# A change to a kernel

A Trainium2 kernel in Tile for eight cores. Each change is traced through the code before it is run; then its result is given, and at the end why.

## The inputs

From the reference program:

~~~python
kernel_name = 'mk_conv_preact_d2_conv_nchw512_6dc32e'
_drawn_inputs = setup_float32
def setup_float32(seed: int = 0):
    np.random.seed(seed)
    _w = jnp.asarray
    def _rec_inputs():
        import jax
        import jax.numpy as jnp
        _gk = jax.random.key(0)
        x = -9.26e-05 + 0.9999 * jax.random.normal(jax.random.fold_in(_gk, 1), (32, 512, 48, 48), jnp.float32)
        return x
    x = _rec_inputs()
    def _L0_conv_setup():
        import jax, jax.numpy as jnp
        import numpy as np
        K = 3
        M = 4
        key = jax.random.key(0)
        ks = jax.random.split(key, 10)
        N, C, H, W = (32, 512, 48, 48)
        Cm = C // M
        P = 512
        sc = 0.05
        x = jax.random.normal(ks[0], (N, C, H, W), jnp.float32)
        Wc = jax.random.normal(ks[1], (Cm, C), jnp.float32) * sc
        bc = jax.random.normal(ks[2], (Cm,), jnp.float32) * sc
        Wkk = jax.random.normal(ks[3], (K * K,), jnp.float32) * sc
        bkk = jax.random.normal(ks[4], (K * K,), jnp.float32) * sc
        Wck = jax.random.normal(ks[5], (Cm, 2), jnp.float32) * sc
        bck = jax.random.normal(ks[6], (Cm,), jnp.float32) * sc
        b_ad = jax.random.normal(ks[7], (Cm,), jnp.float32) * sc
        Wf = jax.random.normal(ks[8], (P, Cm), jnp.float32) * sc
        bf = jax.random.normal(ks[9], (P,), jnp.float32) * sc
        return {'x': x, 'Wc': Wc, 'bc': bc, 'Wkk': Wkk, 'bkk': bkk, 'Wck': Wck, 'bck': bck, 'b_ad': b_ad, 'Wf': Wf, 'bf': bf}
    _L0_conv_all = _L0_conv_setup()
    _L0_conv_in = {k: v for k, v in _L0_conv_all.items() if k in ('Wc', 'bc', 'Wkk', 'bkk', 'Wck', 'bck', 'b_ad', 'Wf', 'bf', )}
    del _L0_conv_all
    def _L1_conv_setup():
        import jax, jax.numpy as jnp
        import numpy as np
        key = jax.random.key(0)
        k1, k2 = jax.random.split(key)
        B, Cin, Cout, K, H, W = (32, 16, 16, 3, 256, 256)
        x = jax.random.normal(k1, (1, B * Cin, H, W), dtype=jnp.float32)
        kernels = jax.random.normal(k2, (B * Cout, Cin, K, K), dtype=jnp.float32)
        return {'x': x, 'kernels': kernels, 'batch_size': B}
    _L1_conv_all = _L1_conv_setup()
    _L1_conv_in = {k: v for k, v in _L1_conv_all.items() if k in ('kernels', )}
    del _L1_conv_all
    return {
        "x": x,
        "L0_conv_Wc": _L0_conv_in["Wc"],
        "L0_conv_bc": _L0_conv_in["bc"],
        "L0_conv_Wkk": _L0_conv_in["Wkk"],
        "L0_conv_bkk": _L0_conv_in["bkk"],
        "L0_conv_Wck": _L0_conv_in["Wck"],
        "L0_conv_bck": _L0_conv_in["bck"],
        "L0_conv_b_ad": _L0_conv_in["b_ad"],
        "L0_conv_Wf": _L0_conv_in["Wf"],
        "L0_conv_bf": _L0_conv_in["bf"],
        "L1_conv_kernels": _L1_conv_in["kernels"],
    }
def setup_float32(seed=0):
    import zlib
    import numpy as np
    out = dict(_drawn_inputs(seed))
    spreads = {}
    factors = {'L0_conv_bc': 8.0,
     'L0_conv_Wkk': 64.0,
     'L0_conv_bkk': 27.782,
     'L0_conv_b_ad': 44.279,
     'L0_conv_bf': 24.515}
    for name, (base, spread) in spreads.items():
        noise = np.random.default_rng([zlib.crc32(name.encode()), seed]).standard_normal(out[name].shape)
        drawn = base * np.exp(spread * noise) if base else spread * noise
        out[name] = jnp.asarray(drawn.astype(out[name].dtype))
    for name, factor in factors.items():
        out[name] = (out[name] * factor).astype(out[name].dtype)
    return out
def setup_inputs():
    return {k: jnp.asarray(v).astype(jnp.bfloat16) for k, v in setup_float32(0).items()}
~~~

## The kernel

This version passes the check below.

~~~python
import concourse.bass as bass
import concourse.tile as tile
from concourse import mybir
from concourse.libnrt import (
    PhysicalAddress,
    get_dma_mask_from_physical,
    logical_to_physical_core_id,
)
BF = mybir.dt.bfloat16
F32 = mybir.dt.float32
ALU = mybir.AluOpType
ACT = mybir.ActivationFunctionType
AX = mybir.AxisListType
ENG = mybir.EngineType
NS = 4
NB = 4
HW = 2304
CH = [(0, 10), (10, 10), (20, 10), (30, 10), (40, 8)]
TAPS = [(-1, -1), (-1, 0), (-1, 1), (0, -1), (0, 1), (1, -1), (1, 0), (1, 1), (0, 0)]
def input_shard_spec():
    return {"x": (("core_a", "core_b", "hbm"), None, None, None)}
def _select(nc, t, pattern, conds, base_val):
    nc.gpsimd.memset(t, base_val)
    for base, mult, steps in conds:
        nc.gpsimd.affine_select(t, t, [[s, n] for s, n in zip(steps, pattern)], ALU.is_ge, 0.0, base=base,
                                channel_multiplier=mult)
def kernel(tc, ins, outs):
    nc = tc.nc
    out = outs[0]
    x = ins["x"]
    from contextlib import ExitStack
    with ExitStack() as es:
        wp = es.enter_context(tc.sbuf_pool(name="wts", bufs=1))
        xp = es.enter_context(tc.sbuf_pool(name="xp", bufs=1))
        sp = es.enter_context(tc.sbuf_pool(name="work", bufs=1))
        st = es.enter_context(tc.sbuf_pool(name="stat", bufs=2))
        rp = es.enter_context(tc.sbuf_pool(name="recv", bufs=1))
        su = es.enter_context(tc.sbuf_pool(name="setup", bufs=1))
        psA = psL = es.enter_context(tc.psum_pool(name="psA", bufs=6))
        psS = es.enter_context(tc.psum_pool(name="psS", bufs=2))
        slots = [[rp.tile([128, HW], BF, name=f"slot{c}_{i}") for i in range(2)] for c in range(1, 8)]
        _compute(tc, nc, ins, x, wp, xp, sp, st, su, psA, psL, psS, out, slots)
def _compute(tc, nc, ins, x, wp, xp, sp, st, su, psA, psL, psS, out, slots, exchange=True):
        X = [[xp.tile([128, HW], BF, name=f"X{s}_{b}") for b in range(NB)] for s in range(NS)]
        def load(s):
            for b in range(NB):
                nc.sync.dma_start(X[s][b][:], x[s, b * 128:(b + 1) * 128].rearrange("c h w -> c (h w)"))
        lr = su.tile([1, 2, 9], BF, name="lr")
        wr = su.tile([1, 384], BF, name="wr")
        nc.scalar.dma_start(wr[:, 0:256], ins["L0_conv_Wck"].rearrange("o j -> (o j)").unsqueeze(0))
        nc.scalar.dma_start(lr[:, 0, :], ins["L0_conv_Wkk"][:].unsqueeze(0))
        nc.scalar.dma_start(lr[:, 1, :], ins["L0_conv_bkk"][:].unsqueeze(0))
        nc.scalar.dma_start(wr[:, 256:384], ins["L0_conv_bck"][:].unsqueeze(0))
        load(0)
        wc_sb = su.tile([128, 512], BF, name="wc_sb")
        nc.sync.dma_start(wc_sb[:], ins["L0_conv_Wc"][:, :])
        k_sb = su.tile([128, 4, 144], BF, name="k_sb")
        nc.sync.dma_start(k_sb[:], ins["L1_conv_kernels"].rearrange("(b p) i k l -> p b (i k l)", p=128))
        wf_sb = su.tile([128, 4, 128], BF, name="wf_sb")
        nc.sync.dma_start(wf_sb[:], ins["L0_conv_Wf"].rearrange("(b p) c -> p b c", p=128))
        vr = wp.tile([6, 128], BF, name="vr")
        nc.sync.dma_start(vr[0:1, :], ins["L0_conv_bc"][:].unsqueeze(0))
        nc.sync.dma_start(vr[1:2, :], ins["L0_conv_b_ad"][:].unsqueeze(0))
        nc.sync.dma_start(vr[2:6, :], ins["L0_conv_bf"].rearrange("(b p) -> b p", p=128))
        for s in range(1, NS):
            load(s)
        ones_f = wp.tile([128, 1], F32, name="ones_f")
        nc.vector.memset(ones_f[:], 1.0)
        warm = wp.tile([128, 1], F32, name="warm")
        nc.scalar.activation(warm[:], ones_f[:], ACT.Abs_reciprocal_sqrt)
        eps = wp.tile([128, 1], F32, name="eps")
        nc.vector.memset(eps[:], 1e-5)
        ones_r = wp.tile([1, 16], BF, name="ones_r")
        nc.vector.memset(ones_r[:], 1.0)
        identb = wp.tile([128, 128], BF, name="identb")
        G16 = wp.tile([128, 8, 16], F32, name="G16")
        Gn = wp.tile([128, 128], F32, name="Gn")
        bd = wp.tile([128, 4, 16], BF, name="bd")
        bd2 = su.tile([128, 4, 16], BF, name="bd2")
        s64 = wp.tile([128, 64], BF, name="s64")
        hm = wp.tile([128, 2], F32, name="hm")
        L = su.tile([1, 3, 9, 12], BF, name="L")
        W3 = su.tile([1, 3, 128], BF, name="W3")
        with tc.manual_schedule(engines={ENG.Pool}):
            _select(nc, identb[:], [128], [(0, 1, [-1]), (0, -1, [1])], 1.0)
            _select(nc, G16[:], [8, 16], [(0, 1, [-16, 0]), (15, -1, [16, 0])], 1.0 / 16.0)
            nc.gpsimd.memset(L[:], 0.0)
            nc.gpsimd.memset(L[:, 1].rearrange("p t k -> p (t k)")[:, 1:108:13], 1.0)
            nc.gpsimd.memset(L[:, 2, :, 11:12], 1.0)
            nc.gpsimd.tensor_copy(L[:, 0, :, 0:1], lr[:, 0, :].unsqueeze(2))
            nc.gpsimd.tensor_copy(L[:, 0, :, 10:11], lr[:, 1, :].unsqueeze(2))
            nc.gpsimd.tensor_copy(W3[:, 0:2, :], wr[:, 0:256].rearrange("p (o j) -> p j o", j=2))
            nc.gpsimd.tensor_copy(W3[:, 2, :], wr[:, 256:384])
            nc.gpsimd.tensor_scalar(bd2[:], G16[:, 4:8, :], 16.0, None, op0=ALU.mult)
            nc.gpsimd.tensor_scalar(bd[:], G16[:, 0:4, :], 16.0, None, op0=ALU.mult)
            nc.gpsimd.tensor_tensor(bd[:], bd[:], bd2[:], ALU.add)
            fpad = [wp.tile([128, 50, 50], BF, name=f"fpad{i}") for i in range(2)]
            nc.gpsimd.memset(fpad[0][:, 0:50:49, :], 0.0)
            nc.gpsimd.memset(fpad[0][:, 1:49, 0:50:49], 0.0)
            nc.gpsimd.tensor_tensor(s64[:], identb[:, 0:64], identb[:, 64:128], ALU.add)
            nc.gpsimd.tensor_scalar(Gn[:], G16[:].rearrange("p a b -> p (a b)"), 1.0 / 2304.0, None, op0=ALU.mult)
            _select(nc, hm[:], [2], [(0, 1, [-64]), (63, -1, [64])], 1.0)
            KE = su.tile([128, 4, 9, 4, 16], BF, name="KE")
            for b in range(NB):
                kv = k_sb[:, b, :].rearrange("p (i t) -> p t i", t=9)
                nc.gpsimd.tensor_copy(KE[:, b], kv.unsqueeze(2).broadcast_to([128, 9, 4, 16]))
            nc.gpsimd.memset(fpad[1][:, 0:50:49, :], 0.0)
            nc.gpsimd.memset(fpad[1][:, 1:49, 0:50:49], 0.0)
        gsT = [wp.tile([12, 128], BF, name=f"gsT{i}") for i in range(2)]
        for g in gsT:
            nc.vector.memset(g[:], 1.0)
        vf = wp.tile([128, 6], F32, name="vf")
        bc, bad, bf = vf[:, 0:1], vf[:, 1:2], vf[:, 2:6]
        WcT = wp.tile([128, 4, 128], BF, name="WcT")
        WfT = wp.tile([128, 4, 128], BF, name="WfT")
        R = wp.tile([12, 9, 128], BF, name="R")
        L1W = wp.tile([128, 4, 9, 64], BF, name="L1W")
        KS = wp.tile([128, 4, 64], F32, name="KS")
        KS2 = wp.tile([128, 4, 2, 64], BF, name="KS2")
        def setup_w(which):
            if which == 0:
                pv = psS.tile([128, 6], BF, name="pv", tag="S")
                nc.tensor.transpose(pv[:], vr[:], identb[0:6, 0:6])
                nc.vector.tensor_copy(vf[:], pv[:])
            src, dst = ((wc_sb[:].rearrange("p (b c) -> p b c", b=4), WcT), (wf_sb[:], WfT))[which]
            pt = psA.tile([128, 4, 128], BF, name="pt", tag="A")
            for b in range(NB):
                nc.tensor.transpose(pt[:, b, :], src[:, b, :], identb[:])
            nc.scalar.copy(dst[:], pt[:])
        prs = []
        def setup_r_mm():
            for t in range(3):
                pr = psL.tile([12, 3, 128], F32, name="pr", tag="A")
                for u in range(3):
                    for j in range(3):
                        nc.tensor.matmul(pr[:, u, :], L[:, j, 3 * t + u, :], W3[:, j, :], start=j == 0, stop=j == 2)
                prs.append(pr)
        def setup_r_ev():
            for t in range(3):
                nc.scalar.copy(R[:, 3 * t:3 * t + 3, :], prs[t][:])
        def keep_warm(n):
            pw = psA.tile([128, 512], F32, name="pw", tag="A")
            for _ in range(n):
                nc.tensor.matmul(pw[:, 0:128], identb[:], identb[:], start=True, stop=True)
        bdv = bd[:].rearrange("p g i -> p (g i)")
        order = [(dy + 1) * 3 + dx + 1 for (dy, dx) in TAPS]
        pas = {}
        def setup_l1_mm(b):
            pa = psL.tile([128, 8, 64], F32, name="pa", tag="A")
            pc = psS.tile([128, 64], F32, name="pc", tag="S")
            kv = KE[:, b].rearrange("p t g i -> p t (g i)")
            for t in range(9):
                for a in range(2):
                    dst = pc[64 * a:64 * a + 64, :] if t == 8 else pa[64 * a:64 * a + 64, t, :]
                    nc.tensor.matmul(dst, kv[:, order[t], :], identb[:, 64 * a:64 * a + 64], start=True, stop=True,
                                     tile_position=(0, 64 * a))
            pas[b] = (pa, pc)
        def setup_l1_ev(b):
            pa, pc = pas[b]
            nc.vector.tensor_tensor(L1W[:, b, 8, :], pc[:], bdv, ALU.mult)
            nc.vector.tensor_tensor(L1W[:, b, 0:8, :], pa[:], bdv.unsqueeze(1).broadcast_to([128, 8, 64]), ALU.mult)
            ks = KS[:, b, :]
            nc.gpsimd.tensor_tensor(ks, L1W[:, b, 0, :], L1W[:, b, 1, :], ALU.add)
            for t in range(2, 9):
                nc.gpsimd.tensor_tensor(ks, ks, L1W[:, b, t, :], ALU.add)
            for a in range(2):
                nc.gpsimd.tensor_scalar(KS2[:, b, a, :], ks, hm[:, a:a + 1], None, op0=ALU.mult)
        G16f = G16[:].rearrange("p a b -> p (a b)")
        class S:
            pass
        def stats0():
            c = S()
            c.sv = st.tile([128, 4, 12], F32, name="sv")
            nc.vector.memset(c.sv[:, :, 2:3], 0.0)
            pms = []
            pm4 = psS.tile([128, 4, 128], F32, name="pm0", tag="S")
            prev = []
            for b in range(NB):
                xt = X[0][b]
                jk = sp.tile([128, HW], BF, name="jk0", tag="xpad", bufs=4)
                nc.scalar.activation(jk[:], xt[:], ACT.Square, scale=1.0 / 48.0, accum_out=c.sv[:, b, 1:2])
                pm = pm4[:, b, :]
                for q in range(18):
                    nc.tensor.matmul(pm, identb[:], xt[:, q * 128:(q + 1) * 128], start=q == 0, stop=q == 17)
                pms.append(pm)
                ops = [op for _, op in maxops(c, xt, b)]
                ops[0]()
                if prev:
                    prev.pop(0)()
                ops[1]()
                if prev:
                    prev.pop(0)()
                    mean(c, pms[b - 1], b - 1)
                    prev.pop(0)()
                prev = ops[2:]
            prev.pop(0)()
            mean(c, pms[3], 3)
            prev.pop(0)()
            prev.pop(0)()
            return c
        def mean_mm(c, s, b):
            if b == 0:
                c.pm = psS.tile([128, 4, 128], F32, name="pm4", tag="S")
            for q in range(18):
                nc.tensor.matmul(c.pm[:, b, :], identb[:], X[s][b][:, q * 128:(q + 1) * 128], start=q == 0,
                                 stop=q == 17)
        def mean(c, pm, b):
            jk2 = sp.tile([128, 128], BF, name="jk2", tag="jk2")
            nc.vector.tensor_scalar(jk2[:], pm, 1.0 / 2304.0, 0.0, op0=ALU.mult, op1=ALU.add,
                                    accum_out=c.sv[:, b, 0:1])
        def maxops(c, xt, b):
            src = xt[:].rearrange("p (a r w) -> p a (r w)", a=3, r=16)
            mx = sp.tile([128, 3, 384], BF, name="mx", bufs=2)
            def first():
                nc.vector.tensor_tensor(mx[:], src[:, :, 0:384], src[:, :, 384:768], ALU.max)
            def half(n):
                return lambda: nc.vector.tensor_tensor(mx[:, :, 0:n], mx[:, :, 0:n], mx[:, :, n:2 * n], ALU.max)
            def last():
                nc.vector.tensor_reduce(c.sv[:, b, 3:12], mx[:, :, 0:48].rearrange("p a (c w) -> p a c w", c=3),
                                        axis=AX.X, op=ALU.max)
            return [(0.67, first), (0.4, half(192)), (0.3, half(96)), (0.2, half(48)), (0.25, last)]
        def stats_tasks(s):
            c = S()
            c.sv = st.tile([128, 4, 12], F32, name="sv")
            dve, act = [], []
            for b in range(NB):
                xt = X[s][b]
                for k in range(2):
                    def square(xt=xt, b=b, k=k):
                        jk = sp.tile([128, 1152], BF, name="jk", tag="jk")
                        nc.scalar.activation(jk[:], xt[:, k * 1152:(k + 1) * 1152], ACT.Square, scale=1.0 / 48.0,
                                             accum_out=c.sv[:, b, 1 + k:2 + k])
                    act.append((1.1, square))
                box = []
                def start(xt=xt, b=b, box=box):
                    box.extend(op for _, op in maxops(c, xt, b))
                    box[0]()
                dve.append((0.67, start))
                for i, us in ((1, 0.4), (2, 0.3), (3, 0.2), (4, 0.25)):
                    dve.append((us, lambda i=i, box=box: box[i]()))
            return c, dve, act
        def norm(s, c, between=None):
            pg = psS.tile([128, 4, 3], F32, name="pg", tag="S")
            nc.tensor.matmul(pg[:], G16f, c.sv[:, :, 0:3], start=True, stop=True)
            if between:
                between()
            gm = st.tile([128, 4, 3], F32, name="gm")
            c.cv = st.tile([128, 4, 10], BF, name="cv")
            nc.vector.tensor_copy(gm[:], pg[:])
            nv = st.tile([128, 4], F32, name="nv")
            nc.vector.tensor_tensor(nv[:], gm[:, :, 0], gm[:, :, 0], ALU.mult)
            nc.vector.tensor_tensor(gm[:, :, 1], gm[:, :, 1], gm[:, :, 2], ALU.add)
            nc.vector.tensor_tensor(c.cv[:, :, 0], c.sv[:, :, 0], gm[:, :, 0], ALU.subtract)
            nc.vector.tensor_tensor(nv[:], nv[:], gm[:, :, 1], ALU.subtract)
            rstd = st.tile([128, 4], F32, name="rstd")
            nc.scalar.activation(rstd[:], nv[:], ACT.Abs_reciprocal_sqrt, scale=-1.0, bias=eps[:])
            nc.vector.tensor_tensor(c.cv[:, :, 1:10], c.sv[:, :, 3:12], gm[:, :, 0:1].broadcast_to([128, 4, 9]),
                                    ALU.subtract)
            c.nmb = st.tile([128, 2, 4], BF, name="nmb")
            nc.vector.tensor_scalar(c.nmb[:, 0, :], gm[:, :, 0], -1.0, None, op0=ALU.mult)
            c.Wcs = st.tile([128, 4, 128], BF, name="Wcs")
            for b in range(NB):
                nc.vector.tensor_scalar(c.Wcs[:, b, :], WcT[:, b, :], rstd[:, b:b + 1], None, op0=ALU.mult)
            nc.vector.scalar_tensor_tensor(c.nmb[:, 1, :], gm[:, :, 0], -1.0, c.nmb[:, 0, :], ALU.mult, ALU.subtract)
        def fbias(s, c):
            pf = psS.tile([128, 1], F32, name="pf", tag="S")
            for b in range(NB):
                for k in range(2):
                    nc.tensor.matmul(pf[:], c.Wcs[:, b, :], c.nmb[:, k, b:b + 1], start=(b == 0 and k == 0),
                                     stop=(b == NB - 1 and k == 1))
            c.fb = st.tile([128, 1], F32, name="fb")
            nc.vector.tensor_tensor(c.fb[:], pf[:], bc, ALU.add)
        def pooled(s, c):
            gT = gsT[s % 2]
            pq = psS.tile([128, 132], F32, name="pq", tag="S")
            for b in range(NB):
                nc.tensor.matmul(pq[0:10, 0:128], c.cv[:, b, :], c.Wcs[:, b, :], start=b == 0, stop=False)
            nc.tensor.matmul(pq[0:10, 0:128], ones_r[0:1, 0:10], vr[0:1, :], start=False, stop=True)
            nc.scalar.activation(gT[0:10, :], pq[0:10, 0:128], ACT.Relu)
        def fconv_mm(s, c, ci):
            r0, nr = CH[ci]
            pA = psA.tile([128, nr, 48], F32, name="pA", tag="A")
            for b in range(NB):
                nc.tensor.matmul(pA[:], c.Wcs[:, b, :], X[s][b][:, r0 * 48:(r0 + nr) * 48], start=b == 0,
                                 stop=b == NB - 1)
            return pA
        def fconv_ev(s, c, ci, pA):
            r0, nr = CH[ci]
            nc.scalar.activation(fpad[s % 2][:, 1 + r0:1 + r0 + nr, 1:49], pA[:], ACT.Relu, bias=c.fb[:])
        def dynw(s, c, t):
            if t == 0:
                c.dW = st.tile([128, 9, 128], BF, name="dW", tag="dW", bufs=1)
            pd = psL.tile([128, 3, 128], F32, name="pd", tag="A")
            nc.tensor.matmul(pd[:], gsT[s % 2][:], R[:, 3 * t:3 * t + 3, :], start=True, stop=True)
            nc.vector.tensor_scalar(c.dW[:, 3 * t:3 * t + 3, :], pd[:], 0.0, None, op0=ALU.max)
        SQ = (((0, 20), (20, 10), (30, 10), (40, 8)), ((0, 20), (20, 28)))
        def f1(s, c, b, i):
            r0, nr = CH[i]
            pX = psL.tile([128, nr, 48], F32, name="pX", tag="A")
            nc.tensor.matmul(pX[:], WfT[:, b, :], c.y[:, r0:r0 + nr, :], start=True, stop=True)
            nc.vector.scalar_tensor_tensor(
                c.xpad[b][:, 1 + r0:1 + r0 + nr, 1:49], pX[:], bf[:, b:b + 1],
                X[s][b][:, r0 * 48:(r0 + nr) * 48].rearrange("p (r w) -> p r w", w=48),
                ALU.add, ALU.add, accum_out=c.s1[b][:, i:i + 1])
        def sq(s, c, b, j):
            r0, nr = SQ[b > 0][j]
            jk = sp.tile([128, nr, 48], BF, name="jk3", tag="jk")
            nc.scalar.activation(jk[:], c.xpad[b][:, 1 + r0:1 + r0 + nr, 1:49], ACT.Square,
                                 accum_out=c.s1[b][:, 5 + j:6 + j])
        def dyn_mm(s, c, i):
            r0, nr = CH[i]
            fp = fpad[s % 2]
            pA = psA.tile([128, nr, 48], F32, name="pY", tag="A")
            for t in range(9):
                dy, dx = t // 3, t % 3
                nc.tensor.matmul(pA[:], c.dW[:, t, :], fp[:, r0 + dy:r0 + dy + nr, dx:dx + 48], start=t == 0,
                                 stop=t == 8)
            nc.scalar.activation(c.y[:, r0:r0 + nr, :], pA[:], ACT.Identity, bias=bad)
        def norm1_a(s, c, b):
            s1 = c.s1[b]
            pg1 = psS.tile([128, 9], F32, name="pg1", tag="S")
            e = 5 + len(SQ[b > 0])
            nc.tensor.matmul(pg1[:, 0:e], Gn[:], s1[:, 0:e], start=True, stop=True)
            m1 = st.tile([128, 2], F32, name="m1")
            nc.vector.reduce_sum(m1[:, 0:1], pg1[:, 0:5], axis=AX.X)
            nc.vector.reduce_sum(m1[:, 1:2], pg1[:, 5:e], axis=AX.X)
            nv1 = st.tile([128, 1], F32, name="nv1")
            nc.vector.scalar_tensor_tensor(nv1[:], m1[:, 0:1], m1[:, 0:1], m1[:, 1:2], ALU.mult, ALU.subtract)
            r1 = st.tile([128, 1], F32, name="r1")
            nc.scalar.activation(r1[:], nv1[:], ACT.Abs_reciprocal_sqrt, scale=-1.0, bias=eps[:])
            xpad = c.xpad[b]
            nc.scalar.activation(xpad[:, 0:50:49, :], m1[:, 0:1].unsqueeze(2).broadcast_to([128, 2, 50]), ACT.Copy)
            nc.scalar.activation(xpad[:, 1:49, 0:50:49], m1[:, 0:1].unsqueeze(2).broadcast_to([128, 48, 2]), ACT.Copy)
            c.n1[b] = (m1, r1)
        def norm1_b(s, c, b):
            m1, r1 = c.n1[b]
            KW = st.tile([128, 9, 64], BF, name="KW")
            nc.vector.tensor_scalar(KW[:, 0:8, :], L1W[:, b, 0:8, :], r1[:], None, op0=ALU.mult)
            nc.vector.scalar_tensor_tensor(KW[:, 8, :], L1W[:, b, 8, :], r1[:], s64[:], ALU.mult, ALU.add)
            nc.vector.scalar_tensor_tensor(m1[:, 0:1], m1[:, 0:1], -1.0, r1[:], ALU.mult, ALU.mult)
            mr = st.tile([128, 2], BF, name="mr")
            nc.vector.tensor_copy(mr[:, 0:1], m1[:, 0:1])
            nc.vector.tensor_tensor(mr[:, 1:2], m1[:, 0:1], mr[:, 0:1], ALU.subtract)
            c.kw[b] = (KW, mr)
        def conv1(s, c, b, hooks):
            xpad = c.xpad[b]
            KW, mr = c.kw[b]
            nb1 = st.tile([128, 2], F32, name="nb1")
            for k in range(3):
                pl = [psL.tile([128, 8, 48], F32, name=f"pl{a}", tag="A") for a in range(2)]
                for t, (dy, dx) in enumerate(TAPS):
                    for a in range(2):
                        for h in range(2):
                            r0 = 24 * h + 8 * k + 1 + dy
                            nc.tensor.matmul(
                                pl[a][64 * h:64 * h + 64], KW[64 * a:64 * a + 64, t, :],
                                xpad[64 * a:64 * a + 64, r0:r0 + 8, 1 + dx:49 + dx],
                                start=t == 0, stop=t == 8, tile_position=(64 * a, 64 * h))
                if k == 0:
                    pbz = psS.tile([128, 2], F32, name="pbz", tag="S")
                    for a in range(2):
                        for h in range(2):
                            for j in range(2):
                                nc.tensor.matmul(pbz[64 * h:64 * h + 64, a:a + 1], KS2[:, b, a, :], mr[:, j:j + 1],
                                                 start=j == 0, stop=j == 1, tile_position=(0, 64 * h))
                    nc.vector.tensor_copy(nb1[:], pbz[:])
                for a in range(2):
                    o = X[s][b][:, a * 1152 + k * 384:a * 1152 + (k + 1) * 384].rearrange("p (r w) -> p r w", w=48)
                    if (a + k) % 2 == 0 and (b % 2 or k):
                        nc.vector.tensor_scalar(o, pl[a][:], nb1[:, a:a + 1], None, op0=ALU.add)
                    else:
                        nc.scalar.activation(o, pl[a][:], ACT.Identity, bias=nb1[:, a:a + 1])
                hooks[k]()
        class Background:
            def __init__(self):
                self.q = ([], [])
                self.owed = [0.0, 0.0]
            def fill(self, dve, act):
                self.q = (dve, act)
                self.owed = [0.0, 0.0]
            def __call__(self, *us):
                for i in range(2):
                    self.owed[i] += us[i]
                    while self.q[i] and self.owed[i] > 0:
                        t, op = self.q[i].pop(0)
                        self.owed[i] -= t
                        op()
        bg = Background()
        def f_chunk(s, c, i):
            p = fconv_mm(s, c, i)
            if i == 0:
                fbias(s, c)
            fconv_ev(s, c, i, p)
            if i == 1:
                pooled(s, c)
        with tc.manual_schedule(engines={ENG.PE, ENG.DVE, ENG.Activation}):
            c = stats0()
            setup_r_mm()
            setup_w(0)
            def gap():
                setup_l1_mm(0)
                keep_warm(20)
            norm(0, c, gap)
            setup_l1_ev(0)
            setup_r_ev()
            for i in range(5):
                f_chunk(0, c, i)
                if i >= 2:
                    dynw(0, c, i - 2)
            setup_w(1)
            n, dve, act = stats_tasks(1)
            bg.fill(dve, act)
            for s in range(NS):
                c.y = sp.tile([128, 48, 48], BF, name="y", tag="y")
                c.xpad = [sp.tile([128, 50, 50], BF, name="xpad", tag="xpad", bufs=4) for b in range(NB)]
                c.s1 = [st.tile([128, 9], F32, name="s1", bufs=5) for b in range(NB)]
                c.n1, c.kw = {}, {}
                for i in range(5):
                    dyn_mm(s, c, i)
                    if i >= 1:
                        for b in range(2):
                            f1(s, c, b, i - 1)
                    if i >= 2:
                        sq(s, c, 0, i - 2)
                    if i < 4:
                        bg(0.8, (1.3, 1.3, 0.6, 0)[i])
                f1(s, c, 0, 4)
                sq(s, c, 0, 3)
                f1(s, c, 1, 4)
                f1(s, c, 2, 0)
                if n:
                    mean_mm(n, s + 1, 0)
                else:
                    keep_warm(16)
                norm1_a(s, c, 0)
                f1(s, c, 2, 1)
                sq(s, c, 1, 0)
                sq(s, c, 1, 1)
                if n:
                    mean_mm(n, s + 1, 1)
                else:
                    keep_warm(16)
                if s == 0:
                    setup_l1_mm(1)
                norm1_b(s, c, 0)
                if s == 0:
                    setup_l1_ev(1)
                def h00():
                    norm1_a(s, c, 1)
                    f1(s, c, 2, 2)
                    f1(s, c, 2, 3)
                    sq(s, c, 2, 0)
                    if s == 0:
                        setup_l1_mm(2)
                    if n:
                        mean_mm(n, s + 1, 2)
                def h01():
                    norm1_b(s, c, 1)
                    f1(s, c, 2, 4)
                    if s == 0:
                        setup_l1_ev(2)
                    sq(s, c, 2, 1)
                    if n:
                        mean_mm(n, s + 1, 3)
                def h02():
                    f1(s, c, 3, 0)
                    f1(s, c, 3, 1)
                    if s == 0:
                        setup_l1_mm(3)
                    if n:
                        for b in range(NB):
                            mean(n, n.pm[:, b, :], b)
                    bg(0.6, 0.8)
                def h10():
                    norm1_a(s, c, 2)
                    f1(s, c, 3, 2)
                    sq(s, c, 3, 0)
                    if s == 0:
                        setup_l1_ev(3)
                    bg(0.6, 0.5)
                def h11():
                    norm1_b(s, c, 2)
                    f1(s, c, 3, 3)
                    f1(s, c, 3, 4)
                    sq(s, c, 3, 1)
                    bg(0, 0.4)
                def h12():
                    bg(1.0, 1.1)
                def h20():
                    norm1_a(s, c, 3)
                    bg(0.9, 1.1)
                def h21():
                    norm1_b(s, c, 3)
                    bg(0.9, 1.1)
                def h22():
                    bg(99, 99)
                def h30():
                    if n:
                        norm(s + 1, n)
                def h31():
                    if n:
                        f_chunk(s + 1, n, 0)
                def h32():
                    if n:
                        f_chunk(s + 1, n, 1)
                        f_chunk(s + 1, n, 2)
                        dynw(s + 1, n, 0)
                        f_chunk(s + 1, n, 3)
                        dynw(s + 1, n, 1)
                        f_chunk(s + 1, n, 4)
                        dynw(s + 1, n, 2)
                conv1(s, c, 0, (h00, h01, h02))
                conv1(s, c, 1, (h10, h11, h12))
                conv1(s, c, 2, (h20, h21, h22))
                if s + 2 < NS:
                    nn, dve, act = stats_tasks(s + 2)
                    bg.fill(dve, act)
                else:
                    nn = None
                conv1(s, c, 3, (h30, h31, h32))
                c, n = n, nn
        if not exchange:
            return
        def store(n, b, t):
            for h in range(2):
                dst = out[n, b * 128:(b + 1) * 128].rearrange("(a c) r w -> c a (r w)", a=2)[:, :, h * 1152:(h + 1) * 1152]
                nc.sync.dma_start(dst, t[64 * h:64 * h + 64, :].rearrange("p (a j) -> p a j", a=2))
        allslots = [t[:] for pair in slots for t in pair]
        with tc.collective(replica_groups=[list(range(8))], sems=16, shared_outs=allslots) as cc:
            arr, credit = cc.sems[0:14], cc.sems[14:16]
            for arm in tc.SwitchCoreId([ENG.Pool, ENG.SP], n=512):
                rank = arm.logical % 8
                base = arm.logical - rank
                def addr(r):
                    phys = logical_to_physical_core_id(base + r, arm.node_id_4)
                    return PhysicalAddress.from_phys(phys, node_id=arm.node_id_4)
                me = addr(rank)
                if rank == 0:
                  with tc.manual_schedule(engines={ENG.Pool, ENG.SP}):
                    for i in range(NS * NB):
                        s, b = divmod(i, NB)
                        store(s, b, X[s][b])
                        for c in range(1, 8):
                            pa = addr(c)
                            slot = slots[c - 1][i % 2]
                            inc = bin(get_dma_mask_from_physical(pa.phys, me.phys)).count("1")
                            cc.wait_inc(arr[(c - 1) * 2 + i % 2], inc, acquire=[slot[:]])
                            store(c * NS + s, b, slot)
                            if i + 2 < NS * NB:
                                cc.remote_sem_update(credit[i % 2], pid=pa.pnc, routing_id=pa.rid,
                                                     dma_engine_mask=get_dma_mask_from_physical(me.phys, pa.phys),
                                                     release=[slot[:]])
                else:
                    z = addr(0)
                    mask = get_dma_mask_from_physical(me.phys, z.phys)
                    back = bin(get_dma_mask_from_physical(z.phys, me.phys)).count("1")
                    for i in range(NS * NB):
                        s, b = divmod(i, NB)
                        if i >= 2:
                            cc.wait_inc(credit[i % 2], back, block_collective=True)
                        cc.remote_dma(slots[rank - 1][i % 2][:], X[s][b][:], remote_sem=arr[(rank - 1) * 2 + i % 2],
                                      pid=z.pnc, routing_id=z.rid, dma_engine_mask=mask)
~~~

## The check

Each version is built for the chip and then run in the instruction-level simulator with its race detector on. The run must end, and the outputs must be finite and agree with the reference within bounds. A version can fail by a data race, a semaphore race, a deadlock, NaN or inf, wrong values, a read of memory that it has not written, or a refusal by the build. The simulator fills memory that was never written with NaN and refuses most reads of bytes that still belong to an earlier tile. Tile gives a tile its slot at its first write; tiles of one tag take their slots in the order in which the code first writes them, while other ready work may be reordered; a deadlock over slots is found when the kernel is built.

## Change 1, to the kernel above

~~~diff
--- before.py
+++ after.py
@@ -115,7 +115,8 @@
         WfT = wp.tile([128, 4, 128], BF, name="WfT")
         R = wp.tile([12, 9, 128], BF, name="R")
         L1W = wp.tile([128, 4, 9, 64], BF, name="L1W")
-        KS = wp.tile([128, 4, 64], F32, name="KS")
+        ksum = su.tile([128, 4, 16], BF, name="ksum")
+        kse = su.tile([128, 4, 4, 16], BF, name="kse")
         KS2 = wp.tile([128, 4, 2, 64], BF, name="KS2")
         def setup_w(which):
             if which == 0:
@@ -159,12 +160,20 @@
             pa, pc = pas[b]
             nc.vector.tensor_tensor(L1W[:, b, 8, :], pc[:], bdv, ALU.mult)
             nc.vector.tensor_tensor(L1W[:, b, 0:8, :], pa[:], bdv.unsqueeze(1).broadcast_to([128, 8, 64]), ALU.mult)
-            ks = KS[:, b, :]
-            nc.gpsimd.tensor_tensor(ks, L1W[:, b, 0, :], L1W[:, b, 1, :], ALU.add)
-            for t in range(2, 9):
-                nc.gpsimd.tensor_tensor(ks, ks, L1W[:, b, t, :], ALU.add)
+        def setup_ks_sum():
+            with nc.allow_low_precision("the bias matmul takes bf16 tap sums"):
+                nc.vector.reduce_sum(ksum[:].rearrange("p b i -> p (b i)"),
+                                     k_sb[:].rearrange("p b (i t) -> p (b i) t", t=9), axis=AX.X)
+            nc.gpsimd.tensor_copy(kse[:], ksum[:].unsqueeze(2).broadcast_to([128, 4, 4, 16]))
+        def setup_ks():
+            pk = psL.tile([128, 4, 64], F32, name="pk", tag="A")
+            for b in range(NB):
+                for a in range(2):
+                    nc.tensor.matmul(pk[64 * a:64 * a + 64, b, :], kse[:, b].rearrange("p g i -> p (g i)"),
+                                     identb[:, 64 * a:64 * a + 64], start=True, stop=True, tile_position=(0, 64 * a))
             for a in range(2):
-                nc.gpsimd.tensor_scalar(KS2[:, b, a, :], ks, hm[:, a:a + 1], None, op0=ALU.mult)
+                nc.vector.scalar_tensor_tensor(KS2[:, :, a, :], pk[:], hm[:, a:a + 1],
+                                               bdv.unsqueeze(1).broadcast_to([128, 4, 64]), ALU.mult, ALU.mult)
         G16f = G16[:].rearrange("p a b -> p (a b)")
         class S:
             pass
@@ -393,7 +402,7 @@
             fconv_ev(s, c, i, p)
             if i == 1:
                 pooled(s, c)
-        with tc.manual_schedule(engines={ENG.PE, ENG.DVE, ENG.Activation}):
+        with tc.manual_schedule(engines={ENG.PE, ENG.DVE, ENG.Activation, ENG.Pool}):
             c = stats0()
             setup_r_mm()
             setup_w(0)
@@ -403,6 +412,7 @@
             norm(0, c, gap)
             setup_l1_ev(0)
             setup_r_ev()
+            setup_ks_sum()
             for i in range(5):
                 f_chunk(0, c, i)
                 if i >= 2:
@@ -442,6 +452,7 @@
                     keep_warm(16)
                 if s == 0:
                     setup_l1_mm(1)
+                    setup_ks()
                 norm1_b(s, c, 0)
                 if s == 0:
                     setup_l1_ev(1)
~~~

### Trace

1. The diff, hunk by hunk.
- Hunk 1: `KS` (pool `wp`, F32 [128,4,64]) goes. `ksum` (BF [128,4,16]) and `kse` (BF [128,4,4,16]) come in `su`.
- Hunk 2: `setup_l1_ev` loses nine-tap Pool adds and two Pool multiplies into `KS2`. `setup_ks_sum` adds a DVE reduction and a Pool copy. `setup_ks` adds eight matmuls into `pk` (PSUM, tag "A") and two DVE writes of `KS2`.
- Hunk 3: the large manual schedule also takes `ENG.Pool`.
- Hunk 4: `setup_ks_sum()` is called after `setup_r_ev()`.
- Hunk 5: `setup_ks()` is called at `s == 0`, after `setup_l1_mm(1)` and before `norm1_b(s, c, 0)`.

2. Space. `KS` took 1024 bytes per partition. `ksum` takes 128 and `kse` 512, so SBUF use falls. `pk` is 4 x 64 x 4 = 1024 bytes, within one 2 KiB bank, and reuses tag "A", so the PSUM total is unchanged.

3. The reduction. `k_sb` is [128,4,144]; with t=9 and i=16, the b step is 144 = 16 x 9, so `"p b (i t) -> p (b i) t"` merges into 64 runs of 9 with step 9. The input is [128,64,9], and the output is `ksum` viewed as [128,64]. Does the bf16 result of a sum meet the builder's low-precision check? The call sits inside `nc.allow_low_precision(...)`, which is the declared exemption for it. The Trainium skill's VectorE page gives FP32 internal compute, so nine bf16 taps are summed and rounded once at the write.

4. Who writes `k_sb` before that read? `nc.sync.dma_start(k_sb[:], ...)` fills all 128 x 4 x 144 elements; Tile's tracked read-after-write dependency makes the DVE wait. `ksum` is written in full (64 elements) before `nc.gpsimd.tensor_copy(kse[:], ...)` reads it.

5. The Pool copy. `ksum[:].unsqueeze(2)` is [128,4,1,16], broadcast to [128,4,4,16], with a partition dim and three free dims. `kse` has the same shape. Both operands are SBUF, so the rule that GpSimd cannot touch PSUM is not in play. Pool's earlier neighbours are the KE copies and fpad memsets of the first manual block; none of them waits on anything in the second block. The producer is on DVE, so the dependency is cross-engine and Tile emits its semaphore. In the second block this copy is now the only Pool instruction, so adding `ENG.Pool` cannot put it behind a later one.

6. The matmuls. For b=0, a=0: stationary `kse[:, 0]` is [128,64] over (g i), moving `identb[:, 0:64]` is [128,64], and the output is `pk[0:64, 0, :]`. The result at partition 16g+i, column o is ksum[o,0,i]. For a=1 it is `pk[64:128, 0, :]` = ksum[64+o,0,i], with tile position (0,64) matching output start 64. Middle trip b=2, a=1: columns 128 to 191 of the bank, partitions 64 to 127. Last, b=3, a=1: columns 192 to 255. All of `pk` is written.

7. Does a later `start=True` damage an earlier b in the same bank? The PSUM page of the Trainium skill says that such a matmul clears bits over the bank and written quadrants, not data. Each region is a single matmul, so nothing later accumulates there, and the earlier values stay readable.

8. The values of `KS2`. Formerly L1W[64a+16g+i, b, t, o] was tap(64a+o,b,i,t) times `bdv`, the nine were added in F32, then multiplied by `hm[:, a]` and rounded to bf16. Now the tap sum is rounded to bf16 in `ksum`, passes exactly through the identity, and is multiplied by `hm` and `bdv`. Is `bdv` a 0/1 mask? `bd` and `bd2` are G16 slices times 16, where G16 holds 1/16 in a block; their sum is 1 where the local group matches, 0 elsewhere. `hm` is 1 on its own half. So the second bf16 write adds no rounding; one rounding remains, as before. `order` only permutes the nine taps, which a full sum ignores.

9. Operands of the DVE write. `pk[:]` [128,4,64] F32 in PSUM is the only PSUM tensor; `hm[:, a:a + 1]` is an F32 [128,1] pointer; `bdv.unsqueeze(1).broadcast_to([128, 4, 64])` is in SBUF; the output `KS2[:, :, a, :]` is [128,4,64] with b step 128. One SBUF tensor input, start partition 0 for every operand: neither the two-PSUM-input warning nor the quadrant hang applies.

10. Slots of tag "A" (six). Could `pk` wait for a slot whose reader comes later in DVE order? Tiles before it at s=0: f1(1,3), f1(0,4), f1(1,4), f1(2,0), f1(2,1), `pa` of b=1. When `pk` comes, the five latest may be held, and f1(1,3) must be freed; its DVE read is issued well before. `pa` of b=1 is read in `setup_l1_ev(1)`, after the two `pk` reads on DVE. Those reads wait only for PE's eight matmuls, which do not wait for `pa`'s release. The next "A" tiles are `pl0`, `pl1` of conv1 b=0, first written after slots freed by f1 reads already queued. No circle appears.

11. Tag "S" (two slots) at this point: `pm4` of the next sample holds one until `h02`; `pc` of b=1 takes the other until `setup_l1_ev(1)`, then `pbz`. `setup_ks` uses no "S" tile, so that order is unaltered.

12. First read of `KS2`: conv1 b=0, k=0, `KS2[:, b, a, :]` with s=0. Does every b exist? Both a writes of `setup_ks` cover b=0..3 and precede conv1 in PE and DVE order; Tile places the PE wait. `L1W` now has no Pool readers, and its DVE readers in `norm1_b` follow their own `setup_l1_ev(b)`: ev(0) before the loop, ev(1) before h01, ev(2) inside h01 with norm1_b(2) in h11, ev(3) in h10 with norm1_b(3) in h21. The removed adds carried no wait that anything else relied on.

13. Bank conflict on `pk`: PE writes and DVE reads one bank, and the read depends on the tile, so Tile orders them; the next owner of the slot waits for its release.

14. Weighing. No step found a fault. The riskiest new access is the DVE read of `pk` into `KS2` between `setup_l1_mm(1)` and `setup_l1_ev(1)`; it is closed because its matmuls need only `kse`, made before the loop, and a slot whose reader is already queued. The bf16 reduction is covered by its explicit exemption, and the rounding matches the former one. The forecast is that the version passes.

Verdict before the run: it passes the check (chance of passing: 88 in 100).

### Result

The version passed the check.

## Why change 1 passed

A near version deadlocked:

~~~text
concourse.bass_interp.DeadlockException: Deadlock detected!
Tile pk_731 (needed by I-732, InstMatmult from kernel.py::172) is waiting for a slot of tag 'S' of pool 'psS' (bufs=2); all of that tag's slots are held by pc_712, pm4_656.
If the tiles on a line above must be live at the same time, raise bufs= for their tag or give some of them another tag.
Core 0, ins I-733, InstMatmult from kernel.py::172 deadlocked waiting for instruction I-732, InstMatmult from kernel.py::172 to start in instruction I-733
Core 0, ins I-734, InstMatmult from kernel.py::172 deadlocked waiting for instruction I-732, InstMatmult from kernel.py::172 to start in instruction I-734
[cut]
~~~

From that version to this one:

~~~diff
--- before.py
+++ after.py
@@ -167,5 +167,5 @@
             nc.gpsimd.tensor_copy(kse[:], ksum[:].unsqueeze(2).broadcast_to([128, 4, 4, 16]))
         def setup_ks():
-            pk = psS.tile([128, 4, 64], F32, name="pk", tag="S")
+            pk = psL.tile([128, 4, 64], F32, name="pk", tag="A")
             for b in range(NB):
                 for a in range(2):
~~~

The change could most easily have broken at the slot for `pk`. `setup_ks()` stands after `setup_l1_mm(1)` and before `setup_l1_ev(1)`, on engines whose order the manual schedule fixes. At `s == 0` both slots of tag "S" are then held: `pm4` until the `mean` reads in `h02`, and `pc` of b=1 until `nc.vector.tensor_tensor(L1W[:, b, 8, :], pc[:], bdv, ALU.mult)`.

In the near version `pk` came from `psS`, tag "S". Its first matmul, I-732, waited for a slot, and the message names the holders: pc_712 and pm4_656. The read that frees `pc` follows the two `KS2` writes on DVE, and those read `pk`. The reads that free `pm4` need the later `mean_mm` matmuls, which stand behind `pk` on PE. Neither slot could be freed.

Here `pk = psL.tile([128, 4, 64], F32, name="pk", tag="A")` uses the pool with six slots. The six "A" tiles before it are those of f1(1,3), f1(0,4), f1(1,4), f1(2,0), f1(2,1), and `pa`. Only the oldest must be free, and its DVE read is queued earlier. The slot rule comes from the task's check and the message; the tile order comes from the code.

On a chip. No chip run of this version is shown, and a pass in the simulator leaves that open.

The trace in hindsight. The forecast was right. Step 10 decided it, with step 11, which found the two "S" slots held by the same `pm4` and `pc` that the near run names.

Step 10: "Those reads wait only for PE's eight matmuls" is false. They also take `hm`, which Pool writes, and this is DVE's first read of it. It cannot close a circle: the `_select` for `hm` precedes the KE copies in Pool's first block and needs nothing from the second.

Step 14: "its matmuls need only `kse`" is false; they also read `identb`, written earlier by Pool.

The result settles the builder's acceptance of the bf16 reduction in step 3 and, within the check's bounds, the values in step 8.

To carry over. When a PSUM tile is added between a tile's matmuls and its evacuation in a manual schedule, list which tiles hold the slots of its tag at that point, and check that one is freed by a read that is queued before the new tile's own reader and needs no matmul queued behind the new tile's matmuls.
